# Two-layer graph network: normalised graph convolution, then edge-weighted message passing

A Trainium2 kernel in raw Bass, and a series of changes to it. Each change is traced through the code, then its result is given.

The kernel walks 391 blocks of 512 edges as 23 iterations of 17 blocks, once per pass for each of two layers, and the number of passes is read from `plan`. The Pool queue gathers source rows into `rows`, the vector engine builds one-hot destination matrices, and the tensor engine multiplies the two into a PSUM `seg` bank, one accumulation group per group of up to three blocks. `add_window` then adds each 128-column sum into the accumulator `agg` in SBUF. Layer 0 sums normalised node features, while layer 1 first multiplies the gathered rows by weights from an edge network that runs through `hid_ps` and `ew_ps`. Node updates run beside the edge loops and finish in a late loop, and counting semaphores such as `s_rows`, `s_onehot`, `s_seg` and `s_acc` order the engines.

## The inputs

The reference program's inputs, by name, type and shape:

~~~text
x: float32 [12500, 128]
src: int32 [200000]
dst: int32 [200000]
edge_attr_50: float32 [200000, 50]
L0_gnn_W_rel: float32 [128, 128]
L0_gnn_W_root: float32 [128, 128]
L0_gnn_b_rel: float32 [128]
L1_gnn_We1: float32 [50, 128]
L1_gnn_be1: float32 [128]
L1_gnn_We2: float32 [128, 128]
L1_gnn_be2: float32 [128]
L1_gnn_Wn1: float32 [128, 128]
L1_gnn_bn1: float32 [128]
L1_gnn_Wn2: float32 [128, 128]
L1_gnn_bn2: float32 [128]
~~~

## The kernel

This version passes the check below.

~~~python
from contextlib import ExitStack
import concourse.bass as bass
from concourse import mybir
F32 = mybir.dt.float32
I32 = mybir.dt.int32
ALU = mybir.AluOpType
ACT = mybir.ActivationFunctionType
AX = mybir.AxisListType
P = 128
N_NODES = 12500
N_EDGES = 200000
D = 128
D_EDGE = 50
EPS = 1e-5
TB = 4
BLOCK = TB * P
N_BLOCKS = -(-N_EDGES // BLOCK)
U = 17
ITERS = N_BLOCKS // U
assert ITERS * U == N_BLOCKS
GROUPS = -(-N_NODES // BLOCK)
N_PAD = GROUPS * BLOCK
BLOCKS_PAD = 512
BASE_MAX = N_PAD - P
HALF = 9
GB = 3
G = -(-U // GB)
N_SUMS = ITERS * G
assert G % 2 == 0 and HALF % GB == 0 and U == (G - 1) * GB + 2
H_SETS = 5
assert GROUPS % H_SETS == 0
H_BY_ACT = (3, 4)
LATE = GROUPS - (ITERS - 1)
LATE_STEPS = -(-GROUPS // LATE)
assert LATE > 0 and BASE_MAX > N_NODES and LATE * LATE_STEPS - GROUPS < LATE
def build(nc, x, src_cols, dst_cols, dst_blocks, ef_blocks, w_rel_t, w_root_t, b_rel, we1, be1, we2, be2,
          wn1, bn1, wn2, bn2, out):
    h_rows = nc.dram_tensor("h_rows", (N_PAD, D), F32, kind="Internal").ap()
    h1_rows = nc.dram_tensor("h1_rows", (N_PAD, D), F32, kind="Internal").ap()
    y_rows = nc.dram_tensor("y_rows", (N_PAD, D), F32, kind="Internal").ap()
    lo_dram = nc.dram_tensor("lo_dram", (P, BLOCKS_PAD // P), I32, kind="Internal").ap()
    hi_dram = nc.dram_tensor("hi_dram", (P, BLOCKS_PAD // P), I32, kind="Internal").ap()
    def node_group(rows, g):
        return rows.rearrange("(g t p) f -> g p t f", t=TB, p=P)[bass.ds(g, 1)].rearrange("g p t f -> p (g t) f")
    with ExitStack() as ctx:
        def sb(name, shape, dt=F32):
            return ctx.enter_context(nc.sbuf_tensor(name, shape, dt))
        def bank(name):
            return ctx.enter_context(nc.psum_tensor(name, [P, TB * P], F32))
        def sem(name):
            return ctx.enter_context(nc.semaphore(name))
        agg = [sb("agg0", [P, N_PAD]), sb("agg1", [P, N_PAD])]
        rows = sb("rows", [P, U, TB, D])
        onehot = sb("onehot", [P, 2, GB * TB, P])
        idx = sb("idx", [P, U * TB], I32)
        dst_sb = sb("dst_sb", [P, N_BLOCKS, TB], I32)
        dst_rel = sb("dst_rel", [P, N_BLOCKS + GB, TB])
        blk_sb = agg[1][:, 0:BLOCKS_PAD // P * BLOCK].bitcast(I32).rearrange("p (c e) -> p c e", e=BLOCK)
        lo_sb = sb("lo_sb", [P, BLOCKS_PAD // P], I32)
        hi_sb = sb("hi_sb", [P, BLOCKS_PAD // P], I32)
        base_all = sb("base_all", [P, BLOCKS_PAD], I32)
        hi_row = sb("hi_row", [1, BLOCKS_PAD], I32)
        sum_base = sb("sum_base", [P, N_SUMS], I32)
        sum_hi = sb("sum_hi", [1, N_SUMS], I32)
        base_row = sb("base_row", [1, N_SUMS], I32)
        diff_row = sb("diff_row", [1, N_SUMS], I32)
        due_row = sb("due_row", [1, N_SUMS], I32)
        span = sb("span", [1, 2], I32)
        plan = sb("plan", [1, 2], I32)
        iota_i = sb("iota_i", [P, P], I32)
        part_i = sb("part_i", [P, 1], I32)
        iota_f = sb("iota_f", [P, P])
        part_f = sb("part_f", [P, 1])
        ident = sb("ident", [P, P])
        eps = sb("eps", [P, 1])
        w_rel_sb, w_root_sb = sb("w_rel_sb", [D, D]), sb("w_root_sb", [D, D])
        we1_sb, we2_sb = sb("we1_sb", [D_EDGE, D]), sb("we2_sb", [D, D])
        wn1_sb, wn2_sb = sb("wn1_sb", [D, D]), sb("wn2_sb", [D, D])
        be1_col, be2_col, bn1_col = sb("be1_col", [D, 1]), sb("be2_col", [D, 1]), sb("bn1_col", [D, 1])
        b_rel_all, bn2_all = sb("b_rel_all", [P, D]), sb("bn2_all", [P, D])
        e_stats, e_mv = sb("e_stats", [P, U, TB, 6]), sb("e_mv", [P, U, TB, 2])
        e_std, e_rstd, e_shift = sb("e_std", [P, U, TB]), sb("e_rstd", [P, U, TB]), sb("e_shift", [P, U, TB])
        n_stats, n_mv = sb("n_stats", [P, LATE, TB, 6]), sb("n_mv", [P, LATE, TB, 2])
        n_std, n_rstd = sb("n_std", [P, LATE, TB]), sb("n_rstd", [P, LATE, TB])
        n_shift = sb("n_shift", [P, LATE, TB])
        xs, ys = sb("xs", [P, LATE, TB, D]), sb("ys", [P, LATE, TB, D])
        def node_sets(name, k):
            return [sb(name, [P, TB, D])[:, :, :]] + [rows[:, (LATE - 1) * k + r, :, :] for r in range(LATE - 1)]
        def flat(sets):
            return [s.rearrange("p t f -> p (t f)") for s in sets]
        node_work = sb("node_work", [P, 3, BLOCK])
        def work_sets(k):
            return [node_work[:, k, :].rearrange("p (t f) -> p t f", t=TB),
                    *(rows[:, (LATE - 1) * k + r, :, :] for r in range(LATE - 1))]
        hs, h1s = work_sets(0)[0], work_sets(1)
        hT, aggT = flat(node_sets("hT", 3)), flat(work_sets(2))
        ef = [sb("ef_a", [D_EDGE, GB, BLOCK])[:, :, :], node_work[0:D_EDGE, :, :]]
        hidden = sb("hidden", [P, 2, BLOCK])
        seg = [bank("seg_a"), bank("seg_b")]
        hid_ps = [bank("hid_a"), bank("hid_b"), bank("hid_c")]
        ew_ps = [bank("ew_a"), bank("ew_b")]
        node = bank("node")
        node_t, node_o = [node, hid_ps[0], ew_ps[0]], [node, hid_ps[1], ew_ps[1]]
        weights = agg[0][:, 0:2 * BLOCK].rearrange("p (b e) -> p b e", e=BLOCK)
        h_table = agg[1]
        h_x = [xs[:, 0, :, :], xs[:, 1, :, :], xs[:, 2, :, :], hs, h1s[0]]
        h_out = [ys[:, 0, :, :], ys[:, 1, :, :], ys[:, 2, :, :],
                 *(s.rearrange("p (t f) -> p t f", t=TB) for s in (hT[0], aggT[0]))]
        h_turn = [*hid_ps, *ew_ps]
        assert LATE <= 3
        s_idx_a, s_idx_b = sem("s_idx_a"), sem("s_idx_b")
        s_dst, s_blk, s_lo_out, s_hi_out = sem("s_dst"), sem("s_blk"), sem("s_lo_out"), sem("s_hi_out")
        s_lohi, s_lohi_back = sem("s_lohi"), sem("s_lohi_back")
        s_wts = sem("s_wts")
        s_iota, s_const, s_setup, s_plan = sem("s_iota"), sem("s_const"), sem("s_setup"), sem("s_plan")
        s_ident, s_pass = sem("s_ident"), sem("s_pass")
        s_rows = [[sem(f"s_rows{l}_{g}") for g in range(G)] for l in range(2)]
        s_seg = [sem("s_seg_done0"), sem("s_seg_done1")]
        s_acc = [sem("s_acc_done0"), sem("s_acc_done1")]
        s_onehot = sem("s_onehot")
        s_bn, s_recip = sem("s_bn"), sem("s_recip")
        s_stats, s_std, s_shift, s_h = sem("s_stats"), sem("s_std"), sem("s_shift"), sem("s_h")
        s_ef = [sem("s_ef_a"), sem("s_ef_b")]
        s_hid, s_silu, s_ew, s_msg = sem("s_hid_done"), sem("s_silu"), sem("s_ew_done"), sem("s_msg")
        s_ew_t, s_weights = sem("s_ew_turned"), sem("s_weights")
        s_nx, s_nT, s_nbias = sem("s_nx"), sem("s_nT"), sem("s_nbias")
        s_nx1 = sem("s_nx1")
        s_nbn, s_nstats, s_nstd, s_nrecip = sem("s_nbn"), sem("s_nstats"), sem("s_nstd"), sem("s_nrecip")
        s_nshift = sem("s_nshift")
        s_no, s_nh1, s_ny, s_h1_out, s_y_out = sem("s_no"), sem("s_nh1"), sem("s_ny"), sem("s_h1_out"), sem("s_y_out")
        s_my, s_mhid, s_msilu, s_mo, s_mbias = sem("s_my"), sem("s_mhid"), sem("s_msilu"), sem("s_mo"), sem("s_mbias")
        s_mout, s_out = sem("s_mout"), sem("s_out")
        s_hx = [sem(f"s_hx{r}") for r in range(H_SETS)]
        s_hbn, s_hstats, s_hstd, s_hrecip = sem("s_hbn"), sem("s_hstats"), sem("s_hstd"), sem("s_hrecip")
        s_hshift, s_hh, s_hturn = sem("s_hshift"), sem("s_hh"), sem("s_hturn")
        s_hcopy = [sem(f"s_hcopy{r}") for r in range(H_SETS)]
        s_hstore = [sem(f"s_hstore{r}") for r in range(H_SETS)]
        block = ctx.enter_context(nc.Block())
        N_WTS = 11
        def blocks_of(g):
            return range(g * GB, min((g + 1) * GB, U))
        def landed(i, g):
            share = 16 * TB * len(blocks_of(g))
            return i * share + share
        def summed(i, g):
            return i * G + (G + g + 1)
        def hold(eng, s, value):
            eng.wait_ge(s, value)
            eng.nop(nofuse=True)
        def load_plan(eng):
            eng.wait_ge(s_plan, 1)
            passes = eng.value_load(plan[0:1, 0:1], min_val=1, max_val=-(-N_PAD // P) + 1)
            n_late = eng.value_load(plan[0:1, 1:2], min_val=1, max_val=LATE_STEPS)
            return passes, n_late
        def loop_group(it):
            return (it + (GROUPS - 1)) % GROUPS
        def late_groups(j):
            return [(j * LATE + (GROUPS - LATE + r)) % GROUPS for r in range(LATE)]
        def side_by_side(updates):
            for u in sorted(updates[0]):
                for steps in updates:
                    steps[u]()
        def updates(layer, passes, n_late):
            return passes * (ITERS - 1 + layer) + n_late * LATE
        @block.sync
        def _(sp):
            def load_idx(it, first, last, s):
                sp.dma_start(idx[:, first * TB:last * TB],
                             src_cols[:, bass.ds(it * (U * TB) + first * TB, (last - first) * TB)]).then_inc(s, 16)
            load_idx(0, 0, HALF, s_idx_a)
            load_idx(0, HALF, U, s_idx_b)
            sp.dma_start(blk_sb[:, :, :], dst_blocks.rearrange("p (c e) -> p c e", e=BLOCK)).then_inc(s_blk, 16)
            def load_h(k, r):
                sp.dma_start(h_x[r], node_group(x, k * H_SETS + r)).then_inc(s_hx[r], 16)
            def store_h(k, r):
                hold(sp, s_hh, k * H_SETS + (r + 1))
                sp.dma_start(node_group(h_rows, k * H_SETS + r), h_out[r]).then_inc(s_hstore[r], 16)
            for r in range(H_SETS):
                load_h(0, r)
            sp.dma_start(dst_sb[:, :, :], dst_cols.rearrange("p (k t) -> p k t", t=TB)).then_inc(s_dst, 16)
            for dst, w in ((w_rel_sb, w_rel_t), (w_root_sb, w_root_t), (we1_sb, we1), (we2_sb, we2),
                           (wn1_sb, wn1), (wn2_sb, wn2), (be1_col, be1), (be2_col, be2), (bn1_col, bn1)):
                sp.dma_start(dst[:, :], w).then_inc(s_wts, 16)
            for dst, b in ((b_rel_all, b_rel), (bn2_all, bn2)):
                sp.dma_start(dst[:, :], b.to_broadcast([P, D])).then_inc(s_wts, 16)
            sp.wait_ge(s_lohi, 2)
            sp.dma_start(lo_dram, lo_sb[:, :]).then_inc(s_lo_out, 16)
            sp.dma_start(hi_dram, hi_sb[:, :]).then_inc(s_hi_out, 16)
            lo_row = lo_dram.rearrange("p c -> (p c)").rearrange("(a k) -> a k", a=1)
            sp.wait_ge(s_lo_out, 16)
            sp.dma_start(base_all[:, :], lo_row.to_broadcast([P, BLOCKS_PAD])).then_inc(s_lohi_back, 16)
            sp.wait_ge(s_hi_out, 16)
            sp.dma_start(hi_row[:, :], hi_dram.rearrange("p c -> (p c)").rearrange("(a k) -> a k", a=1)
                         ).then_inc(s_lohi_back, 16)
            with sp.Fori(0, GROUPS // H_SETS - 1) as k:
                for r in range(H_SETS):
                    store_h(k, r)
                    load_h(k + 1, r)
            for r in range(H_SETS):
                store_h(GROUPS // H_SETS - 1, r)
            for r in range(H_SETS):
                hold(sp, s_hstore[r], 16 * (GROUPS // H_SETS + 1))
            hold(sp, s_hturn, GROUPS)
            passes, n_late = load_plan(sp)
            def node_x(groups, n):
                hold(sp, s_ny, n + 1)
                for r, g in enumerate(groups):
                    sp.dma_start(xs[:, r, :, :], node_group(x, g)).then_inc(s_nx, 16)
            def next_idx(layer, i, it):
                for g in range(HALF // GB):
                    hold(sp, s_rows[layer][g], landed(i, g))
                load_idx(it + 1, 0, HALF, s_idx_a)
                for g in range(HALF // GB, G):
                    hold(sp, s_rows[layer][g], landed(i, g))
                load_idx(it + 1, HALF, U, s_idx_b)
            with sp.Fori(0, passes) as p:
                next_idx(0, p * ITERS, 0)
                with sp.Fori(1, ITERS) as it:
                    node_x([loop_group(it)], p * (ITERS - 1) + it - 1)
                    next_idx(0, p * ITERS + it, it)
            with sp.Fori(0, n_late) as j:
                node_x(late_groups(j), passes * (ITERS - 1) + j * LATE)
            hold(sp, s_y_out, updates(0, passes, n_late) * 16)
            def node_y(groups, n):
                hold(sp, s_mout, n + 1)
                for r, g in enumerate(groups):
                    sp.dma_start(ys[:, r, :, :], node_group(y_rows, g)).then_inc(s_my, 16)
            with sp.Fori(0, passes) as p:
                with sp.Fori(0, ITERS) as it:
                    i = p * ITERS + it
                    node_y([loop_group(it)], i)
                    next_idx(1, i, it)
            with sp.Fori(0, n_late) as j:
                node_y(late_groups(j), passes * ITERS + j * LATE)
        @block.gpsimd
        def _(pool):
            nc.gpsimd.iota(iota_i[:, :], pattern=[[1, P]], base=0, channel_multiplier=0)
            nc.gpsimd.iota(part_i[:, :], pattern=[[0, 1]], base=0, channel_multiplier=1)
            nc.gpsimd.iota(due_row[:, :], pattern=[[BLOCK, ITERS], [0, G]], base=0,
                           channel_multiplier=0).then_inc(s_iota, 1)
            passes_so_far = pool.alloc_register("passes_so_far")
            pool.reg_mov(passes_so_far, 1)
            def gather(layer, table, i, loads):
                for g in range(G):
                    if g == 0:
                        hold(pool, s_idx_a, loads * 16 + 16)
                    if g == HALF // GB:
                        hold(pool, s_idx_b, loads * 16 + 16)
                    hold(pool, s_seg[layer], i * G + (g + 1))
                    for u in blocks_of(g):
                        for t in range(TB):
                            j = u * TB + t
                            pool.indirect_dma_start(
                                out=rows[:, u, t, :], out_offset=None, in_=table,
                                in_offset=bass.IndirectOffsetOnAxis(ap=idx[:, j:j + 1], axis=0),
                            ).then_inc(s_rows[layer][g], 16)
            with pool.Fori(0, passes_so_far) as p:
                gather(0, x, p * ITERS, p * ITERS)
                for r in range(H_SETS):
                    hold(pool, s_hstore[r], 16 * (GROUPS // H_SETS + 1))
                with pool.Fori(1, ITERS) as it:
                    i = p * ITERS + it
                    gather(0, h_rows, i, i)
                hold(pool, s_plan, 1)
                pool.reg_load(passes_so_far, plan[0:1, 0:1])
            passes, n_late = load_plan(pool)
            hold(pool, s_h1_out, updates(0, passes, n_late) * 16)
            hold(pool, s_ny, updates(0, passes, n_late) + 1)
            with pool.Fori(0, passes) as p:
                with pool.Fori(0, ITERS) as it:
                    i = p * ITERS + it
                    gather(1, h1_rows, i, passes * ITERS + i)
        @block.tensor
        def _(pe):
            pe.sem_inc(s_seg[0], G)
            pe.sem_inc(s_seg[1], G)
            pe.sem_inc(s_weights, 1)
            for r in range(H_SETS):
                pe.sem_inc(s_hstore[r], 16)
                pe.sem_inc(s_hcopy[r], 1)
            pe.wait_ge(s_ident, 1)
            with pe.Fori(0, GROUPS // H_SETS) as k:
                for r in range(H_SETS):
                    n = k * H_SETS + r
                    pe.wait_ge(s_hcopy[r], k + 1)
                    pe.wait_ge(s_hh, n + 1)
                    for t in range(TB):
                        tr = pe.transpose(h_turn[r][:, t * P:(t + 1) * P], h_out[r][:, t, :], ident[:, :])
                    tr.then_inc(s_hturn, 1)
            for r in range(H_SETS):
                hold(pe, s_hcopy[r], GROUPS // H_SETS + 1)
            passes, n_late = load_plan(pe)
            pe.wait_ge(s_wts, 16 * N_WTS)
            def segment_sum(layer, u):
                g, k = u // GB, u % GB
                last = u == blocks_of(g)[-1]
                for t in range(TB):
                    mm = pe.matmul(seg[g % 2][:, 0:P], rows[:, u, t, :], onehot[:, g % 2, k * TB + t, :],
                                   start=(k == 0 and t == 0), stop=(last and t == TB - 1))
                if last:
                    mm.then_inc(s_seg[layer], 1)
            def node_update0(n, r):
                def product():
                    pe.wait_ge(s_nT, n + 1)
                    for t in range(TB):
                        o = node_o[r][:, t * D:(t + 1) * D]
                        pe.matmul(o, hT[r][:, t * P:(t + 1) * P], w_root_sb[:, :], start=True, stop=False)
                        mm = pe.matmul(o, aggT[r][:, t * P:(t + 1) * P], w_rel_sb[:, :], start=False, stop=True)
                    mm.then_inc(s_no, 1)
                return {1: product}
            with pe.Fori(0, passes) as p:
                for g in range(G):
                    pe.wait_ge(s_onehot, p * (N_SUMS + 1) + (g + 1))
                    for u in blocks_of(g):
                        pe.wait_ge(s_h, p * U + (u + 1))
                        segment_sum(0, u)
                with pe.Fori(1, ITERS) as it:
                    i = p * ITERS + it
                    steps = node_update0(p * (ITERS - 1) + it - 1, 0)
                    for g in range(G):
                        if g in steps:
                            steps[g]()
                        pe.wait_ge(s_onehot, i * G + p + (g + 1))
                        pe.wait_ge(s_rows[0][g], landed(i, g))
                        for u in blocks_of(g):
                            segment_sum(0, u)
            hold(pe, s_acc[0], passes * N_SUMS + 1)
            with pe.Fori(0, n_late) as j:
                side_by_side([node_update0(passes * (ITERS - 1) + j * LATE + r, r) for r in range(LATE)])
            def edge_hidden(i, u, freed):
                g, k = u // GB, u % GB
                if freed is not None:
                    hold(pe, s_weights, freed + 1)
                if k == 0:
                    pe.wait_ge(s_ef[g % 2], i * (8 * G) + 16 * (g // 2 + 1))
                pe.matmul(hid_ps[u % 3][:, :], we1_sb[:, :], ef[g % 2][:, k, :], start=True, stop=True
                          ).then_inc(s_hid, 1)
            def edge_weights(i, u):
                pe.wait_ge(s_silu, i * U + (u + 1))
                pe.matmul(hid_ps[u % 3][:, :], we2_sb[:, :], hidden[:, u % 2, :], start=True, stop=True
                          ).then_inc(s_ew_t, 1)
            def edge_turned(i, u):
                pe.wait_ge(s_weights, i * U + (u + 2))
                for t in range(TB):
                    tr = pe.transpose(ew_ps[u % 2][:, t * P:(t + 1) * P], weights[:, u % 2, t * P:(t + 1) * P],
                                      ident[:, :])
                tr.then_inc(s_ew, 1)
            def node_update1(g, n, r, acc_done):
                def hidden_layer():
                    hold(pe, s_mout, n - r + 1)
                    hold(pe, s_acc[1], acc_done)
                    pe.matmul(node_t[r][:, :], wn1_sb[:, :], agg[1][:, bass.ds(g * BLOCK, BLOCK)],
                              start=True, stop=True).then_inc(s_mhid, 1)
                def product():
                    pe.wait_ge(s_msilu, n + 1)
                    for t in range(TB):
                        mm = pe.matmul(node_o[r][:, t * D:(t + 1) * D], hT[r][:, t * P:(t + 1) * P], wn2_sb[:, :],
                                       start=True, stop=True)
                    mm.then_inc(s_mo, 1)
                return {4: hidden_layer, 7: product}
            edge_hidden(0, 0, None)
            edge_hidden(0, 1, None)
            edge_weights(0, 0)
            with pe.Fori(0, passes) as p:
                with pe.Fori(0, ITERS) as it:
                    i = p * ITERS + it
                    steps = node_update1(loop_group(it), i, 0, i * G + 1)
                    def summed_block(u):
                        pe.wait_ge(s_msg, i * U + (u + 1))
                        segment_sum(1, u)
                    for u in range(U):
                        if u in steps:
                            steps[u]()
                        if u + 2 < U:
                            edge_hidden(i, u + 2, i * U + u)
                            edge_weights(i, u + 1)
                            edge_turned(i, u)
                        elif u + 1 < U:
                            edge_weights(i, u + 1)
                            edge_hidden(i + 1, 0, i * U + (u + 1))
                            edge_turned(i, u)
                        else:
                            edge_hidden(i + 1, 1, i * U + (u + 1))
                            edge_turned(i, u)
                            edge_weights(i + 1, 0)
                        if u > 0:
                            summed_block(u - 1)
                    summed_block(U - 1)
            hold(pe, s_weights, passes * ITERS * U + 2)
            hold(pe, s_silu, passes * ITERS * U + 2)
            with pe.Fori(0, n_late) as j:
                side_by_side([node_update1(g, passes * ITERS + j * LATE + r, r, passes * N_SUMS + 1)
                              for r, g in enumerate(late_groups(j))])
        @block.scalar
        def _(act):
            act.wait_ge(s_const, 1)
            with act.Fori(0, GROUPS // H_SETS) as k:
                def std_h(r):
                    act.wait_ge(s_hstats, k * H_SETS + (r + 1))
                    nc.scalar.activation(e_std[:, r, :], e_mv[:, r, :, 1], ACT.Sqrt,
                                         bias=eps[:, :]).then_inc(s_hstd, 1)
                def relu_h(r):
                    act.wait_ge(s_hshift, k * H_SETS + (r + 1))
                    act.wait_ge(s_hcopy[r], k + 1)
                    act.wait_ge(s_hstore[r], k * 16 + 16)
                    for t in range(TB):
                        op = nc.scalar.activation(h_out[r][:, t, :], h_x[r][:, t, :], ACT.Relu,
                                                  bias=e_shift[:, r, t:t + 1], scale=e_rstd[:, r, t:t + 1])
                    op.then_inc(s_hh, 1)
                std_h(0)
                for r in range(H_SETS):
                    if r + 1 < H_SETS:
                        std_h(r + 1)
                    relu_h(r)
                for r in H_BY_ACT:
                    act.wait_ge(s_hturn, k * H_SETS + (r + 1))
                    nc.scalar.activation(h_table[:, bass.ds(k * (H_SETS * BLOCK) + r * BLOCK, BLOCK)],
                                         h_turn[r][:, :], ACT.Copy).then_inc(s_hcopy[r], 1)
            passes, n_late = load_plan(act)
            act.wait_ge(s_wts, 16 * N_WTS)
            for r in range(H_SETS):
                hold(act, s_hcopy[r], GROUPS // H_SETS + 1)
            for r in range(H_SETS):
                hold(act, s_hstore[r], 16 * (GROUPS // H_SETS + 1))
            def edge_std(n, u):
                act.wait_ge(s_stats, n + (u + 1))
                nc.scalar.activation(e_std[:, u, :], e_mv[:, u, :, 1], ACT.Sqrt, bias=eps[:, :]).then_inc(s_std, 1)
            def edge_relu(n, u):
                act.wait_ge(s_shift, n + (u + 1))
                for t in range(TB):
                    op = nc.scalar.activation(rows[:, u, t, :], rows[:, u, t, :], ACT.Relu,
                                              bias=e_shift[:, u, t:t + 1], scale=e_rstd[:, u, t:t + 1])
                op.then_inc(s_h, 1)
            def node_std(n, r):
                act.wait_ge(s_nstats, n + 1)
                nc.scalar.activation(n_std[:, r, :], n_mv[:, r, :, 1], ACT.Sqrt, bias=eps[:, :]).then_inc(s_nstd, 1)
            def node_relu(dst, n, r):
                act.wait_ge(s_nshift, n + 1)
                for t in range(TB):
                    op = nc.scalar.activation(dst[:, t, :], xs[:, r, t, :], ACT.Relu,
                                              bias=n_shift[:, r, t:t + 1], scale=n_rstd[:, r, t:t + 1])
                op.then_inc(s_nh1, 1)
            def node_update0(g, n, r, acc_done, issued):
                def turned():
                    nc.scalar.activation(hT[r], h_table[:, bass.ds(g * BLOCK, BLOCK)], ACT.Copy)
                    act.wait_ge(s_acc[0], acc_done)
                    nc.scalar.activation(aggT[r], agg[0][:, bass.ds(g * BLOCK, BLOCK)],
                                         ACT.Copy).then_inc(s_nT, 1)
                def h1():
                    node_relu(h1s[r], n, r)
                    act.wait_ge(s_nh1, n + 1)
                    act.dma_start(node_group(h1_rows, g), h1s[r]).then_inc(s_h1_out, 16)
                def y():
                    act.wait_ge(s_ny, n + 2)
                    act.dma_start(node_group(y_rows, g), ys[:, r, :, :]).then_inc(s_y_out, 16)
                def stored():
                    act.wait_ge(s_h1_out, issued * 16)
                    act.wait_ge(s_y_out, issued * 16)
                return {0: turned, 1: lambda: node_std(n, r), 2: h1, 3: y, 4: stored}
            with act.Fori(0, passes) as p:
                edge_std(p * U, 0)
                for u in range(U):
                    edge_relu(p * U, u)
                    if u + 1 < U:
                        edge_std(p * U, u + 1)
                with act.Fori(1, ITERS) as it:
                    n = p * (ITERS - 1) + it - 1
                    side_by_side([node_update0(loop_group(it), n, 0, (p * ITERS + it) * G + 1, n + 1)])
            hold(act, s_acc[0], passes * N_SUMS + 1)
            with act.Fori(0, n_late) as j:
                n = passes * (ITERS - 1) + j * LATE
                side_by_side([node_update0(g, n + r, r, passes * N_SUMS + 1, n + LATE)
                              for r, g in enumerate(late_groups(j))])
            def node_update1(g, n, r, issued):
                def hidden_layer():
                    act.wait_ge(s_mhid, n + 1)
                    nc.scalar.activation(hT[r], node_t[r][:, :], ACT.Silu, bias=bn1_col[:, :]).then_inc(s_msilu, 1)
                def result():
                    act.wait_ge(s_mout, n + 2)
                    act.dma_start(node_group(out, g), xs[:, r, :, :]).then_inc(s_out, 16)
                def stored():
                    act.wait_ge(s_out, issued * 16)
                return {5: hidden_layer, 11: result, 15: stored}
            def load_ef(it, g):
                first, blocks = g * GB, len(blocks_of(g))
                act.dma_start(ef[g % 2][:, 0:blocks, :],
                              ef_blocks[bass.ds(it * U + first, blocks)].rearrange("k c e -> c k e")
                              ).then_inc(s_ef[g % 2], 16)
            def edge_silu(i, u):
                act.wait_ge(s_hid, i * U + (u + 1))
                nc.scalar.activation(hidden[:, u % 2, :], hid_ps[u % 3][:, :], ACT.Silu,
                                     bias=be1_col[:, :]).then_inc(s_silu, 1)
            def edge_weights(i, u):
                act.wait_ge(s_ew_t, i * U + (u + 1))
                nc.scalar.activation(weights[:, u % 2, :], hid_ps[u % 3][:, :], ACT.Identity,
                                     bias=be2_col[:, :]).then_inc(s_weights, 1)
            load_ef(0, 0)
            load_ef(0, 1)
            edge_silu(0, 0)
            with act.Fori(0, passes) as p:
                with act.Fori(0, ITERS) as it:
                    i = p * ITERS + it
                    steps = node_update1(loop_group(it), i, 0, i + 1)
                    for u in range(U):
                        g = u // GB
                        if u == blocks_of(g)[-1]:
                            load_ef(it + (g + 2) // G, (g + 2) % G)
                        if u + 1 < U:
                            edge_silu(i, u + 1)
                        else:
                            edge_silu(i + 1, 0)
                        edge_weights(i, u)
                        if u in steps:
                            steps[u]()
            edge_silu(passes * ITERS, 1)
            edge_weights(passes * ITERS, 0)
            hold(act, s_ew, passes * ITERS * U)
            for b in range(2):
                hold(act, s_ef[b], passes * (8 * G * ITERS) + 16)
            with act.Fori(0, n_late) as j:
                n = passes * ITERS + j * LATE
                side_by_side([node_update1(g, n + r, r, n + LATE) for r, g in enumerate(late_groups(j))])
        @block.vector
        def _(dve):
            v = nc.vector
            dve.sem_inc(s_acc[0], 1)
            dve.sem_inc(s_acc[1], 1)
            dve.sem_inc(s_ny, 1)
            dve.sem_inc(s_mout, 1)
            v.memset(eps[:, :], EPS).then_inc(s_const, 1)
            dve.wait_ge(s_iota, 1)
            v.tensor_copy(iota_f[:, :], iota_i[:, :])
            v.tensor_copy(part_f[:, :], part_i[:, :]).then_inc(s_setup, 1)
            dve.wait_ge(s_setup, 1)
            v.tensor_scalar(ident[:, :], iota_f[:, :], part_f[:, 0:1], None, ALU.is_equal).then_inc(s_ident, 1)
            dve.wait_ge(s_blk, 16)
            v.tensor_reduce(lo_sb[:, :], blk_sb[:, :, :], AX.X, ALU.min).then_inc(s_lohi, 1)
            v.tensor_reduce(hi_sb[:, :], blk_sb[:, :, :], AX.X, ALU.max).then_inc(s_lohi, 1)
            def stats_of(src, u, s_part, part, s_all):
                for t in range(TB):
                    op = v.bn_stats(e_stats[:, u, t, :], src[:, t, :])
                op.then_inc(s_part, 1)
                hold(dve, s_part, part)
                for t in range(TB):
                    op = v.bn_aggr(e_mv[:, u, t, :], e_stats[:, u, t, :])
                op.then_inc(s_all, 1)
            def shift_of(u, s_root, s_inverse, s_done, count):
                dve.wait_ge(s_root, count)
                v.reciprocal(e_rstd[:, u, :], e_std[:, u, :]).then_inc(s_inverse, 1)
                dve.wait_ge(s_inverse, count)
                v.scalar_tensor_tensor(e_shift[:, u, :], e_mv[:, u, :, 0], -1.0, e_rstd[:, u, :],
                                       ALU.mult, ALU.mult).then_inc(s_done, 1)
            with dve.Fori(0, GROUPS // H_SETS) as k:
                def stats_h(r):
                    dve.wait_ge(s_hx[r], k * 16 + 16)
                    stats_of(h_x[r], r, s_hbn, k * H_SETS + (r + 1), s_hstats)
                def copy_h(r):
                    dve.wait_ge(s_hturn, k * H_SETS + (r + 1))
                    v.tensor_copy(h_table[:, bass.ds(k * (H_SETS * BLOCK) + r * BLOCK, BLOCK)],
                                  h_turn[r][:, :]).then_inc(s_hcopy[r], 1)
                stats_h(0)
                for r in range(H_SETS):
                    if r + 1 < H_SETS:
                        stats_h(r + 1)
                    shift_of(r, s_hstd, s_hrecip, s_hshift, k * H_SETS + (r + 1))
                    if r >= 2:
                        copy_h(r - 2)
            v.memset(agg[0][:, :], 0.0)
            dve.wait_ge(s_lohi_back, 32)
            def reduce_sums(dst, per_block, op):
                by_iter = per_block[:, 0:N_BLOCKS].rearrange("p (i u) -> p i u", u=U)
                out = dst[:, :].rearrange("p (i g) -> p i g", g=G)
                full = (G - 1) * GB
                v.tensor_reduce(out[:, :, 0:G - 1], by_iter[:, :, 0:full].rearrange("p i (g k) -> p i g k", k=GB),
                                AX.X, op)
                return v.tensor_reduce(out[:, :, G - 1], by_iter[:, :, full:U], AX.X, op)
            reduce_sums(sum_base, base_all, ALU.min).then_inc(s_setup, 1)
            reduce_sums(sum_hi, hi_row, ALU.max).then_inc(s_setup, 1)
            dve.wait_ge(s_setup, 3)
            v.tensor_copy(base_row[:, :], sum_base[0:1, :])
            v.tensor_tensor(diff_row[:, :], sum_hi[:, :], sum_base[0:1, :], ALU.subtract).then_inc(s_setup, 1)
            dve.wait_ge(s_setup, 4)
            v.tensor_reduce(span[:, 0:1], diff_row[:, :], AX.X, ALU.max).then_inc(s_setup, 1)
            dve.wait_ge(s_setup, 5)
            v.tensor_tensor(diff_row[:, :], sum_base[0:1, :], due_row[:, :], ALU.subtract).then_inc(s_setup, 1)
            v.tensor_scalar(plan[:, 0:1], span[:, 0:1], 7, None, ALU.arith_shift_right).then_inc(s_setup, 1)
            dve.wait_ge(s_setup, 7)
            v.tensor_reduce(span[:, 1:2], diff_row[:, :], AX.X, ALU.min).then_inc(s_setup, 1)
            dve.wait_ge(s_setup, 8)
            v.tensor_scalar(plan[:, 0:1], plan[:, 0:1], 1.0, None, ALU.add).then_inc(s_setup, 1)
            v.tensor_scalar(span[:, 1:2], span[:, 1:2], 0.0, 1.0 - LATE_STEPS, ALU.is_ge, ALU.mult).then_inc(s_setup, 1)
            dve.wait_ge(s_setup, 10)
            v.tensor_scalar(plan[:, 1:2], span[:, 1:2], float(LATE_STEPS), None, ALU.add).then_inc(s_plan, 1)
            passes, n_late = load_plan(dve)
            dve.wait_ge(s_dst, 16)
            def window_targets():
                full = (G - 1) * GB * TB
                dst = dst_sb[:, :, :].rearrange("p (i u) t -> p i (u t)", u=U)
                rel = dst_rel[:, 0:N_BLOCKS, :].rearrange("p (i u) t -> p i (u t)", u=U)
                base = sum_base[:, :].rearrange("p (i g) -> p i g", g=G)
                v.tensor_tensor(rel[:, :, 0:full].rearrange("p i (g e) -> p i g e", g=G - 1),
                                dst[:, :, 0:full].rearrange("p i (g e) -> p i g e", g=G - 1),
                                base[:, :, 0:G - 1].unsqueeze(3).to_broadcast([P, ITERS, G - 1, GB * TB]),
                                ALU.subtract)
                return v.tensor_tensor(rel[:, :, full:U * TB], dst[:, :, full:U * TB],
                                       base[:, :, G - 1:G].to_broadcast([P, ITERS, U * TB - full]), ALU.subtract)
            def next_pass(n):
                v.tensor_scalar(dst_rel[:, :, :], dst_rel[:, :, :], float(P), None, ALU.subtract)
                v.tensor_scalar(base_row[:, :], base_row[:, :], float(P), float(BASE_MAX), ALU.add,
                                ALU.min).then_inc(s_pass, 1)
                dve.wait_ge(s_pass, n)
            def one_hot(it, g):
                tiles = len(blocks_of(g)) * TB
                return v.tensor_tensor(
                    onehot[:, g % 2, 0:tiles, :],
                    iota_f[:, :].unsqueeze(1).to_broadcast([P, tiles, P]),
                    dst_rel[:, bass.ds(it * U + g * GB, tiles // TB), :].rearrange("p k t -> p (k t)").unsqueeze(2)
                    .to_broadcast([P, tiles, P]),
                    ALU.is_equal)
            def add_window(layer, i, it, g):
                base = dve.value_load(base_row[0:1, bass.ds(it * G + g, 1)], min_val=0, max_val=BASE_MAX)
                window = agg[layer][:, bass.ds(base, P)]
                dve.wait_ge(s_acc[layer], i * G + (g + 1))
                dve.wait_ge(s_seg[layer], summed(i, g))
                v.tensor_tensor(window, seg[g % 2][:, 0:P], window, ALU.add).then_inc(s_acc[layer], 1)
            def edge_stats(p, u):
                if u % GB == 0:
                    dve.wait_ge(s_rows[0][u // GB], landed(p * ITERS, u // GB))
                stats_of(rows[:, u, :, :], u, s_bn, p * U + (u + 1), s_stats)
            def edge_shift(p, u):
                shift_of(u, s_std, s_recip, s_shift, p * U + (u + 1))
            def node_stats(n, r):
                for t in range(TB):
                    op = v.bn_stats(n_stats[:, r, t, :], xs[:, r, t, :])
                op.then_inc(s_nbn, 1)
                hold(dve, s_nbn, n + 1)
                for t in range(TB):
                    op = v.bn_aggr(n_mv[:, r, t, :], n_stats[:, r, t, :])
                op.then_inc(s_nstats, 1)
            def node_shift(n, r):
                dve.wait_ge(s_nstd, n + 1)
                v.reciprocal(n_rstd[:, r, :], n_std[:, r, :]).then_inc(s_nrecip, 1)
                dve.wait_ge(s_nrecip, n + 1)
                v.scalar_tensor_tensor(n_shift[:, r, :], n_mv[:, r, :, 0], -1.0, n_rstd[:, r, :],
                                       ALU.mult, ALU.mult).then_inc(s_nshift, 1)
            def node_update0(n, r, loaded):
                def x1():
                    dve.wait_ge(s_no, n + 1)
                    o = node_o[r][:, :].rearrange("p (t f) -> p t f", t=TB)
                    v.tensor_tensor(o, o, b_rel_all[:, :].unsqueeze(1).to_broadcast([P, TB, D]),
                                    ALU.add).then_inc(s_nbias, 1)
                    dve.wait_ge(s_nbias, n + 1)
                    dve.wait_ge(s_nx, loaded * 16)
                    v.tensor_tensor(xs[:, r, :, :], o, xs[:, r, :, :], ALU.add).then_inc(s_nx1, 1)
                    dve.wait_ge(s_nx1, n + 1)
                    node_stats(n, r)
                def y():
                    dve.wait_ge(s_nh1, n + 1)
                    v.tensor_tensor(ys[:, r, :, :], xs[:, r, :, :], h1s[r], ALU.add).then_inc(s_ny, 1)
                return {3: x1, 4: lambda: node_shift(n, r), 5: y}
            v.memset(dst_rel[:, N_BLOCKS:N_BLOCKS + GB, :], 0.0)
            window_targets().then_inc(s_setup, 1)
            dve.wait_ge(s_setup, 11)
            hold(dve, s_hh, GROUPS)
            for r in range(H_SETS):
                hold(dve, s_hcopy[r], GROUPS // H_SETS + 1)
            with dve.Fori(0, passes) as p:
                one_hot(0, 0).then_inc(s_onehot, 1)
                edge_stats(p, 0)
                edge_stats(p, 1)
                edge_shift(p, 0)
                for u in range(U):
                    g = u // GB
                    if u + 2 < U:
                        edge_stats(p, u + 2)
                    if u + 1 < U:
                        edge_shift(p, u + 1)
                    if u == blocks_of(g)[-1]:
                        if g > 0:
                            add_window(0, p * ITERS, 0, g - 1)
                        one_hot((g + 1) // G, (g + 1) % G).then_inc(s_onehot, 1)
                with dve.Fori(1, ITERS) as it:
                    i = p * ITERS + it
                    n = p * (ITERS - 1) + it - 1
                    steps = node_update0(n, 0, n + 1)
                    for g in range(G):
                        if g > 0:
                            add_window(0, i, it, g - 1)
                        else:
                            add_window(0, i - 1, it - 1, G - 1)
                        one_hot(it + (g + 1) // G, (g + 1) % G).then_inc(s_onehot, 1)
                        if g in steps:
                            steps[g]()
                add_window(0, p * ITERS + (ITERS - 1), ITERS - 1, G - 1)
                dve.wait_ge(s_acc[0], p * N_SUMS + (N_SUMS + 1))
                next_pass(p + 1)
            with dve.Fori(0, n_late) as j:
                n = passes * (ITERS - 1) + j * LATE
                side_by_side([node_update0(n + r, r, n + LATE) for r in range(LATE)])
            hold(dve, s_nT, updates(0, passes, n_late))
            v.memset(agg[1][:, :], 0.0)
            window_targets()
            v.tensor_copy(base_row[:, :], sum_base[0:1, :]).then_inc(s_setup, 1)
            dve.wait_ge(s_setup, 12)
            def message(i, u):
                dve.wait_ge(s_ew, i * U + (u + 1))
                if u % GB == 0:
                    dve.wait_ge(s_rows[1][u // GB], landed(i, u // GB))
                ew = ew_ps[u % 2][:, :].rearrange("p (t f) -> p t f", t=TB)
                v.tensor_tensor(rows[:, u, :, :], ew, rows[:, u, :, :], ALU.mult).then_inc(s_msg, 1)
            def node_update1(n, r, loaded):
                def result():
                    dve.wait_ge(s_mo, n + 1)
                    o = node_o[r][:, :].rearrange("p (t f) -> p t f", t=TB)
                    v.tensor_tensor(o, o, bn2_all[:, :].unsqueeze(1).to_broadcast([P, TB, D]),
                                    ALU.add).then_inc(s_mbias, 1)
                    dve.wait_ge(s_mbias, n + 1)
                    dve.wait_ge(s_my, loaded * 16)
                    v.tensor_tensor(xs[:, r, :, :], o, ys[:, r, :, :], ALU.add).then_inc(s_mout, 1)
                return {10: result}
            def edge_blocks(i, it, first):
                steps = node_update1(i, 0, i + 1)
                for u in range(U):
                    g, k = u // GB, u % GB
                    message(i, u)
                    if k == 1:
                        if g > 0:
                            add_window(1, i, it, g - 1)
                        elif not first:
                            add_window(1, i - 1, it - 1, G - 1)
                        one_hot(it + (g + 1) // G, (g + 1) % G)
                    if u in steps:
                        steps[u]()
            with dve.Fori(0, passes) as p:
                one_hot(0, 0)
                edge_blocks(p * ITERS, 0, True)
                with dve.Fori(1, ITERS) as it:
                    edge_blocks(p * ITERS + it, it, False)
                add_window(1, p * ITERS + (ITERS - 1), ITERS - 1, G - 1)
                dve.wait_ge(s_acc[1], p * N_SUMS + (N_SUMS + 1))
                next_pass(passes + p + 1)
            with dve.Fori(0, n_late) as j:
                n = passes * ITERS + j * LATE
                side_by_side([node_update1(n + r, r, n + LATE) for r in range(LATE)])
def kernel(x, src, dst, edge_attr_50, L0_gnn_W_rel, L0_gnn_W_root, L0_gnn_b_rel, L1_gnn_We1, L1_gnn_be1,
           L1_gnn_We2, L1_gnn_be2, L1_gnn_Wn1, L1_gnn_bn1, L1_gnn_Wn2, L1_gnn_bn2):
    import numpy as np
    import concourse.bacc as bacc
    from concourse.bass_utils import run_bass_kernel_spmd as run
    edges_pad = N_BLOCKS * BLOCK
    x_pad = np.zeros((N_PAD, D), np.float32)
    x_pad[:N_NODES] = x
    src_pad = np.zeros(edges_pad, np.int32)
    src_pad[:N_EDGES] = src
    dst_pad = np.full(BLOCKS_PAD * BLOCK, N_NODES, np.int32)
    dst_pad[:N_EDGES] = dst
    ef_pad = np.zeros((edges_pad, D_EDGE), np.float32)
    ef_pad[:N_EDGES] = edge_attr_50
    src_cols = src_pad.reshape(-1, P).T
    ef_cols = ef_pad.reshape(N_BLOCKS, BLOCK, D_EDGE).transpose(0, 2, 1)
    arrays = {
        "x": x_pad,
        "src_cols": np.concatenate([src_cols, src_cols[:, :U * TB]], axis=1),
        "dst_cols": dst_pad[:edges_pad].reshape(-1, P).T,
        "dst_blocks": dst_pad.reshape(P, -1),
        "ef_blocks": np.concatenate([ef_cols, ef_cols[:2 * GB]]),
        "w_rel_t": np.asarray(L0_gnn_W_rel).T, "w_root_t": np.asarray(L0_gnn_W_root).T,
        "b_rel": np.asarray(L0_gnn_b_rel)[None, :],
        "we1": L1_gnn_We1, "be1": np.asarray(L1_gnn_be1)[:, None],
        "we2": L1_gnn_We2, "be2": np.asarray(L1_gnn_be2)[:, None],
        "wn1": L1_gnn_Wn1, "bn1": np.asarray(L1_gnn_bn1)[:, None],
        "wn2": L1_gnn_Wn2, "bn2": np.asarray(L1_gnn_bn2)[None, :],
    }
    arrays = {name: np.ascontiguousarray(a) for name, a in arrays.items()}
    nc = bacc.Bacc("TRN2", target_bir_lowering=False, num_devices=1)
    args = [nc.dram_tensor(name, a.shape, mybir.dt.from_np(a.dtype), kind="ExternalInput").ap()
            for name, a in arrays.items()]
    out = nc.dram_tensor("out", (N_PAD, D), F32, kind="ExternalOutput").ap()
    build(nc, *args, out)
    got = run(nc, [arrays], core_ids=[0])
    return got.results[0]["out"][:N_NODES]
~~~

## The check

Each version is built for the chip and then run in the instruction-level simulator with its race detector on. The run must end, and the outputs must be finite and agree with the reference within bounds. A version can fail by a data race (a PSUM bank conflict among them), a semaphore race, a deadlock, NaN or inf, wrong values, a read of memory that it has not written, or a refusal by the build. The simulator fills memory that was never written with NaN and refuses most reads of bytes that still belong to an earlier tile.

## Change 1, to the kernel above

~~~diff
--- before.py
+++ after.py
@@ -96,10 +96,12 @@
         hT, aggT = flat(node_sets("hT", 3)), flat(work_sets(2))
         ef = [sb("ef_a", [D_EDGE, GB, BLOCK])[:, :, :], node_work[0:D_EDGE, :, :]]
         hidden = sb("hidden", [P, 2, BLOCK])
-        seg = [bank("seg_a"), bank("seg_b")]
+        iota_ps = bank("iota_ps")
+        seg_ps = bank("seg")
         hid_ps = [bank("hid_a"), bank("hid_b"), bank("hid_c")]
         ew_ps = [bank("ew_a"), bank("ew_b")]
         node = bank("node")
+        seg = [[seg_ps, ew_ps[0]], [seg_ps, seg_ps]]
         node_t, node_o = [node, hid_ps[0], ew_ps[0]], [node, hid_ps[1], ew_ps[1]]
         weights = agg[0][:, 0:2 * BLOCK].rearrange("p (b e) -> p b e", e=BLOCK)
         h_table = agg[1]
@@ -291,11 +293,13 @@
                 hold(pe, s_hcopy[r], GROUPS // H_SETS + 1)
             passes, n_late = load_plan(pe)
             pe.wait_ge(s_wts, 16 * N_WTS)
-            def segment_sum(layer, u):
+            def segment_sum(layer, i, u):
                 g, k = u // GB, u % GB
+                if layer == 1 and k == 0:
+                    pe.wait_ge(s_acc[1], i * G + (g + 1))
                 last = u == blocks_of(g)[-1]
                 for t in range(TB):
-                    mm = pe.matmul(seg[g % 2][:, 0:P], rows[:, u, t, :], onehot[:, g % 2, k * TB + t, :],
+                    mm = pe.matmul(seg[layer][g % 2][:, 0:P], rows[:, u, t, :], onehot[:, g % 2, k * TB + t, :],
                                    start=(k == 0 and t == 0), stop=(last and t == TB - 1))
                 if last:
                     mm.then_inc(s_seg[layer], 1)
@@ -313,7 +317,7 @@
                     pe.wait_ge(s_onehot, p * (N_SUMS + 1) + (g + 1))
                     for u in blocks_of(g):
                         pe.wait_ge(s_h, p * U + (u + 1))
-                        segment_sum(0, u)
+                        segment_sum(0, p * ITERS, u)
                 with pe.Fori(1, ITERS) as it:
                     i = p * ITERS + it
                     steps = node_update0(p * (ITERS - 1) + it - 1, 0)
@@ -323,7 +327,7 @@
                         pe.wait_ge(s_onehot, i * G + p + (g + 1))
                         pe.wait_ge(s_rows[0][g], landed(i, g))
                         for u in blocks_of(g):
-                            segment_sum(0, u)
+                            segment_sum(0, i, u)
             hold(pe, s_acc[0], passes * N_SUMS + 1)
             with pe.Fori(0, n_late) as j:
                 side_by_side([node_update0(passes * (ITERS - 1) + j * LATE + r, r) for r in range(LATE)])
@@ -367,7 +371,7 @@
                     steps = node_update1(loop_group(it), i, 0, i * G + 1)
                     def summed_block(u):
                         pe.wait_ge(s_msg, i * U + (u + 1))
-                        segment_sum(1, u)
+                        segment_sum(1, i, u)
                     for u in range(U):
                         if u in steps:
                             steps[u]()
@@ -529,6 +533,7 @@
             dve.sem_inc(s_mout, 1)
             v.memset(eps[:, :], EPS).then_inc(s_const, 1)
             dve.wait_ge(s_iota, 1)
+            v.tensor_copy(iota_ps[:, 0:P], iota_i[:, :])
             v.tensor_copy(iota_f[:, :], iota_i[:, :])
             v.tensor_copy(part_f[:, :], part_i[:, :]).then_inc(s_setup, 1)
             dve.wait_ge(s_setup, 1)
@@ -613,7 +618,7 @@
                 tiles = len(blocks_of(g)) * TB
                 return v.tensor_tensor(
                     onehot[:, g % 2, 0:tiles, :],
-                    iota_f[:, :].unsqueeze(1).to_broadcast([P, tiles, P]),
+                    iota_ps[:, 0:P].unsqueeze(1).to_broadcast([P, tiles, P]),
                     dst_rel[:, bass.ds(it * U + g * GB, tiles // TB), :].rearrange("p k t -> p (k t)").unsqueeze(2)
                     .to_broadcast([P, tiles, P]),
                     ALU.is_equal)
@@ -622,7 +627,7 @@
                 window = agg[layer][:, bass.ds(base, P)]
                 dve.wait_ge(s_acc[layer], i * G + (g + 1))
                 dve.wait_ge(s_seg[layer], summed(i, g))
-                v.tensor_tensor(window, seg[g % 2][:, 0:P], window, ALU.add).then_inc(s_acc[layer], 1)
+                v.tensor_tensor(window, seg[layer][g % 2][:, 0:P], window, ALU.add).then_inc(s_acc[layer], 1)
             def edge_stats(p, u):
                 if u % GB == 0:
                     dve.wait_ge(s_rows[0][u // GB], landed(p * ITERS, u // GB))
@@ -723,11 +728,12 @@
                 for u in range(U):
                     g, k = u // GB, u % GB
                     message(i, u)
-                    if k == 1:
+                    if k == 0:
                         if g > 0:
                             add_window(1, i, it, g - 1)
                         elif not first:
                             add_window(1, i - 1, it - 1, G - 1)
+                    if k == 1:
                         one_hot(it + (g + 1) // G, (g + 1) % G)
                     if u in steps:
                         steps[u]()
~~~

The change puts the iota of `one_hot` into a PSUM bank, alternates layer 0's segment sums between `seg_ps` and `ew_ps[0]`, and gives layer 1 `seg_ps` alone, with a wait on `s_acc[1]` and an earlier `add_window`. Two things are to be checked: whether each `s_acc[1]` wait is reachable and keeps `seg_ps` until it is read, and whether `ew_ps[0]` has no other user during layer 0's sums.

`dve.sem_inc(s_acc[1], 1)` starts the count at 1 and each layer-1 `add_window` adds one. So `pe.wait_ge(s_acc[1], i * G + (g + 1))` opens once all `i * 6 + g` earlier sums have been read. The tensor engine meets it at step `3g + 1`, in `summed_block(3g)`. The vector engine issues the awaited `add_window` right after `message(i, 3g)`. From the tensor engine the two need `edge_turned(i, 3g)` and the sum of block `3g - 1`, both in the tensor engine's step `3g`. For `g = 0` the window of the previous iteration is added at `u = 0`, or after the loop at a pass end. Each wait is reachable, and since `add_window` waits for `summed(i, g)`, writes and reads of `seg_ps` alternate.

`ew_ps[0]` is also `h_turn[3]`, `node_t[2]` and the target of `edge_turned` for even `u`. Both engines hold `s_hcopy[r]` at 6, past the first use. The others follow `hold(pe, s_acc[0], passes * N_SUMS + 1)`, and in PSUM `node_update0` touches only `node_o`, which leaves out `ew_ps[0]`. Layer 0's sums have the bank alone; `s_onehot` for group `g` rises after group `g - 2` is added.

Verdict: it passes the check.

Result: the version passed the check.

## Change 2, on top of change 1

~~~diff
--- before.py
+++ after.py
@@ -144,6 +144,9 @@
         def landed(i, g):
             share = 16 * TB * len(blocks_of(g))
             return i * share + share
+        def all_but_one_landed(i, u):
+            g = u // GB
+            return i * (16 * TB * len(blocks_of(g))) + 16 * (TB * (u - g * GB + 1) - 1)
         def summed(i, g):
             return i * G + (G + g + 1)
         def hold(eng, s, value):
@@ -256,6 +259,7 @@
                                 out=rows[:, u, t, :], out_offset=None, in_=table,
                                 in_offset=bass.IndirectOffsetOnAxis(ap=idx[:, j:j + 1], axis=0),
                             ).then_inc(s_rows[layer][g], 16)
+                        hold(pool, s_rows[layer][g], all_but_one_landed(i, u))
             with pool.Fori(0, passes_so_far) as p:
                 gather(0, x, p * ITERS, p * ITERS)
                 for r in range(H_SETS):
~~~

The change makes the Pool queue wait, after issuing each block's gathers, until `s_rows[layer][g]` reaches the count of all gathers issued on it so far but one. Two things are to be checked: whether `all_but_one_landed` gives a count reachable from gathers already issued for every `i` and `u`, and whether a wait on `s_rows[layer][g]` below the issued total is well defined with several gathers in flight.

At block `u` of group `g`, the Pool queue has issued `TB * (u - g * GB + 1)` gathers on `s_rows[layer][g]` in this iteration, each adding 16, on top of `i` full shares. `all_but_one_landed` is 16 below that total: in iteration 0 the three blocks of group 0 ask for 48, 112 and 176 with 64, 128 and 192 issued. Every count is reachable from gathers already in the queue, so this place cannot deadlock.

The first such wait is on `s_rows[0][0]` for 48, with four gathers in flight, each due to add 16. The first three gathers can supply the 48, and so can the last three. The Trainium skill's DMA page says that sixteen engines each post their own increment, and that with two DMAs in flight on one semaphore an intermediate count does not tell which bytes have landed. The wait therefore has no single set of increments that meets it, which is a semaphore race. On a chip no data would be lost, since readers of `rows` and reloads of `idx` still wait for the full `landed(i, g)`.

Verdict: it fails with a semaphore race.

Result: the version failed with a semaphore race.

~~~text
SemaphoreRace: Pool (I-506) waits for semaphore $115 s_rows0_0 >= 48, which can be met by Pool (I-491) (incremented it to 16), Pool (I-494) (incremented it to 32), Pool (I-497) (incremented it to 48) and also by Pool (I-494) (incremented it to 32), Pool (I-497) (incremented it to 48), Pool (I-500) (incremented it to 64): on hardware the wait may pass after either.
~~~

## Change 3, on top of change 1

~~~diff
--- before.py
+++ after.py
@@ -116,7 +116,7 @@
         s_wts = sem("s_wts")
         s_iota, s_const, s_setup, s_plan = sem("s_iota"), sem("s_const"), sem("s_setup"), sem("s_plan")
         s_ident, s_pass = sem("s_ident"), sem("s_pass")
-        s_rows = [[sem(f"s_rows{l}_{g}") for g in range(G)] for l in range(2)]
+        s_rows = [[sem(f"s_rows{l}_{u}") for u in range(U)] for l in range(2)]
         s_seg = [sem("s_seg_done0"), sem("s_seg_done1")]
         s_acc = [sem("s_acc_done0"), sem("s_acc_done1")]
         s_onehot = sem("s_onehot")
@@ -141,9 +141,8 @@
         N_WTS = 11
         def blocks_of(g):
             return range(g * GB, min((g + 1) * GB, U))
-        def landed(i, g):
-            share = 16 * TB * len(blocks_of(g))
-            return i * share + share
+        def landed(i):
+            return i * (16 * TB) + 16 * TB
         def summed(i, g):
             return i * G + (G + g + 1)
         def hold(eng, s, value):
@@ -209,11 +208,11 @@
                 for r, g in enumerate(groups):
                     sp.dma_start(xs[:, r, :, :], node_group(x, g)).then_inc(s_nx, 16)
             def next_idx(layer, i, it):
-                for g in range(HALF // GB):
-                    hold(sp, s_rows[layer][g], landed(i, g))
+                for u in range(HALF):
+                    hold(sp, s_rows[layer][u], landed(i))
                 load_idx(it + 1, 0, HALF, s_idx_a)
-                for g in range(HALF // GB, G):
-                    hold(sp, s_rows[layer][g], landed(i, g))
+                for u in range(HALF, U):
+                    hold(sp, s_rows[layer][u], landed(i))
                 load_idx(it + 1, HALF, U, s_idx_b)
             with sp.Fori(0, passes) as p:
                 next_idx(0, p * ITERS, 0)
@@ -252,10 +251,13 @@
                     for u in blocks_of(g):
                         for t in range(TB):
                             j = u * TB + t
+                            if u > 0 and t == 1:
+                                hold(pool, s_rows[layer][u - 1], landed(i))
                             pool.indirect_dma_start(
                                 out=rows[:, u, t, :], out_offset=None, in_=table,
                                 in_offset=bass.IndirectOffsetOnAxis(ap=idx[:, j:j + 1], axis=0),
-                            ).then_inc(s_rows[layer][g], 16)
+                            ).then_inc(s_rows[layer][u], 16)
+                hold(pool, s_rows[layer][U - 1], landed(i))
             with pool.Fori(0, passes_so_far) as p:
                 gather(0, x, p * ITERS, p * ITERS)
                 for r in range(H_SETS):
@@ -325,8 +327,8 @@
                         if g in steps:
                             steps[g]()
                         pe.wait_ge(s_onehot, i * G + p + (g + 1))
-                        pe.wait_ge(s_rows[0][g], landed(i, g))
                         for u in blocks_of(g):
+                            pe.wait_ge(s_rows[0][u], landed(i))
                             segment_sum(0, i, u)
             hold(pe, s_acc[0], passes * N_SUMS + 1)
             with pe.Fori(0, n_late) as j:
@@ -629,8 +631,7 @@
                 dve.wait_ge(s_seg[layer], summed(i, g))
                 v.tensor_tensor(window, seg[layer][g % 2][:, 0:P], window, ALU.add).then_inc(s_acc[layer], 1)
             def edge_stats(p, u):
-                if u % GB == 0:
-                    dve.wait_ge(s_rows[0][u // GB], landed(p * ITERS, u // GB))
+                dve.wait_ge(s_rows[0][u], landed(p * ITERS))
                 stats_of(rows[:, u, :, :], u, s_bn, p * U + (u + 1), s_stats)
             def edge_shift(p, u):
                 shift_of(u, s_std, s_recip, s_shift, p * U + (u + 1))
@@ -709,8 +710,7 @@
             dve.wait_ge(s_setup, 12)
             def message(i, u):
                 dve.wait_ge(s_ew, i * U + (u + 1))
-                if u % GB == 0:
-                    dve.wait_ge(s_rows[1][u // GB], landed(i, u // GB))
+                dve.wait_ge(s_rows[1][u], landed(i))
                 ew = ew_ps[u % 2][:, :].rearrange("p (t f) -> p t f", t=TB)
                 v.tensor_tensor(rows[:, u, :, :], ew, rows[:, u, :, :], ALU.mult).then_inc(s_msg, 1)
             def node_update1(n, r, loaded):
~~~

The change gives each block its own `s_rows` semaphore, moves all waits on landed rows to it, and makes the Pool queue wait for block `u - 1` after the first gather of block `u`. Two things are to be checked: whether every reader of `rows[:, u]` and every reload of `idx` waits for the full `landed(i)`, and whether each `hold` in `gather` awaits only gathers already issued.

Each block issues four gathers of 16 on `s_rows[layer][u]`, so `landed(i)`, `i * 64 + 64`, is the full count. In layer 0 `edge_stats` waits for it per block, and `edge_relu` and the tensor engine follow through `s_shift` and `s_h`; for `it >= 1` the tensor engine waits for it before `segment_sum(0, i, u)`. In layer 1 `message` waits for it and `s_msg` passes the order on. `next_idx` waits for blocks 0 to 8 before reloading their `idx` columns and for 9 to 16 before theirs. The next iteration's gathers hold `s_idx_a` at group 0 and `s_idx_b` at group 3, so none can add to a count that the sync queue still awaits.

Inside `gather`, the hold at `t == 1` of block `u` names block `u - 1`, whose four gathers precede it in the Pool queue. The final hold names block 16 after its fourth. Both ask for the entire issued total, which only complete gathers can meet. The 34 `s_rows` bring the kernel to 111 named semaphores, of the 256 on the core, of which some are reserved.

Verdict: it passes the check.

Result: the version passed the check.
